# A change to a kernel

A Trainium2 kernel in raw Bass. Each change is traced through the code before it is run; then its result is given, and at the end why.

## The inputs

The reference program's inputs, by name, type and shape:

~~~text
L0_attn_x: float32 [4, 1024, 128]
L0_attn_Wqkv: float32 [128, 384]
L0_attn_Wproj: float32 [128, 128]
L0_ffn_Wg: float32 [128, 512]
L0_ffn_bg: float32 [512]
L0_ffn_Wu: float32 [128, 512]
L0_ffn_bu: float32 [512]
L0_ffn_Wd: float32 [512, 128]
L0_ffn_bd: float32 [128]
L0_ffn_Wq: float32 [128, 512]
L0_ffn_keys: float32 [4, 64, 2, 64]
L0_ffn_down_embed: float32 [512, 128]
L0_ffn_up_embed: float32 [512, 128]
~~~

## The kernel

This version passes the check below. Parts that the changes do not touch are left out, as marked.

~~~python
import numpy as np
import concourse.bass as bass
from concourse import mybir
from contextlib import ExitStack
F32 = mybir.dt.float32
BF16 = mybir.dt.bfloat16
ALU = mybir.AluOpType
ACT = mybir.ActivationFunctionType
AX = mybir.AxisListType
START = 1
B, T, D = 4, 1024, 128
H, DH = 16, 8
F = 512
NEXP, NKEYS, RH, KPH = 512, 64, 4, 8
HALF = D // 2
P = 128
NT = T // P
CHUNK = 512
NC = T // CHUNK
TPC = CHUNK // P
NF = F // P
PAIRS = H // 2
GROUPS = H // 4
XI = NEXP // NKEYS
TERMS = [(0, 0), (0, 1), (1, 0), (0, 2), (1, 1), (2, 0)]
KQ = len(TERMS) * DH
ROWS = P // 2
SCALE = float(DH) ** -0.5
MASKED = -1.0e30
EPS = 1e-5
NCAND = 20
def max_units(st):
    c, half = st // 2, st % 2
    units = []
    for i in range(c * TPC, (c + 1) * TPC):
        for k0 in range(0, P * (i + 1), CHUNK):
            w = min(CHUNK, P * (i + 1) - k0)
            n = max(1, CHUNK // w)
            units += [(i, k0, w, list(range(h + e, h + 2 * n, 2)))
                      for h in range(half * H // 2, (half + 1) * H // 2, 2 * n) for e in range(2)]
    return units
STAGES_A = 2 * NC
EXP_UNITS = []
# ... lines 44 to 47 left out
UNITS = len(EXP_UNITS)
PRODS = UNITS // 4
CHUNK1 = GROUPS * TPC * 4
STAGE_STARTS = [0, CHUNK1 // 2, CHUNK1, (CHUNK1 + UNITS) // 2]
NRING = 4
NSB = 2
def chunk_of(n):
    return int(n >= CHUNK1)
def last_product(c, g):
    return (0, CHUNK1)[c] // 4 + (g + 1) * (c + 1) * TPC - 1
COPIERS = ("scalar", "vector")
COPIED_BY = {k: "scalar" for k in ("negmaxT", "sim", "down", "gate", "yT")}
COPIED_BY.update({k: "vector" for k in ("max", "xT", "qkv", "parts", "up", "experts", "y", "outT")})
SUMS = [("hidden", c, NF - 1) for c in range(NC)] + [("out", c, NF) for c in range(NC)]
NSUM = len(SUMS)
RETRIEVAL = [("sim", 0), ("top", 1.5), ("cand", 2.5), ("best", 3.5), ("dif", 4.3), ("weights", 5),
             ("zsum", 6.2), ("zinv", 7), ("keep", 9), ("inside", 14), ("clip", 15)]
STAGES = [kind for kind, _ in RETRIEVAL]
PREPARE = ("ln", "xn", "xT", "qkv", "split", "parts", "gate", "up")
EARLY = 14
PHASES = [("A", len(max_units(0)) + EARLY, 0.75), ("P", UNITS, 0.85), ("M", 2 * NC * NF, 1.35)]
MAX_BY = [0, 6, 46, 108]
RETRIEVE_AT = [("M", 9.5, 0), ("A", 5, 0), ("P", 4, 0), ("P", 24, 0), ("P", 46, 0), ("P", 68, 2), ("P", 90, 2),
               ("P", 112, 2)]
EXPERTS_AT = (43, 136)
PREP_AT, PREP_STEP = 92, 10
def build_slots():
    slots = {}
    line, now, begin = [], 0.0, {}
    for phase, steps, length in PHASES:
# ... lines 78 to 81 left out
    total = now
    def put(phase, step, *tasks):
        slots.setdefault((phase, step), []).extend(tasks)
    def put_at(time, *tasks):
        time %= total
        _, phase, k = next((e for e in line if e[0] >= time), line[0])
        put(phase, k, *tasks)
# ... lines 89 to 102 left out
    for n, (phase, start, slack) in enumerate(RETRIEVE_AT):
        for kind, after in RETRIEVAL:
# ... lines 105 to 116 left out
    for c in range(NC):
        for g in range(GROUPS):
            at = 4 * (last_product(c, g) + 1) + 2
            put(*(("P", at) if at < UNITS else ("M", 0)), ("ycopy", c, g))
            put(*(("P", at + 3) if at < UNITS else ("M", 1)), ("y", c, g))
    put("P", CHUNK1 + 10, ("yT", 0))
    for e in range(NF + 1):
        put("P", CHUNK1 + 13 + 2 * e, ("out", 0, e))
        put("M", 4 + e // 3, ("out", 1, e))
    put("P", CHUNK1 + 26, ("outT", 0))
    put("M", 3, ("yT", 1))
    put("M", 8, ("outT", 1))
    put("P", PREP_AT - 20, ("ln",))
    for c in range(NC):
        put("P", PREP_AT - 12 + 4 * c, ("xn", c))
        put("P", PREP_AT - 8 + 4 * c, ("xT", c))
    for n in range(NT + 1):
        at = PREP_AT + PREP_STEP * n
        if n >= 1:
            put("P", at - 2, ("split", n - 1))
        if n < NT:
            put("P", at, ("qkv", n))
        if n >= 1:
            put("P", at + 2, ("parts", n - 1))
    for k in range(NC * NF):
        slots.setdefault(("M", k), []).insert(0, ("gate", k // NF, k % NF))
        slots.setdefault(("M", NC * NF + k), []).insert(0, ("up", k // NF, k % NF))
    return slots
SLOTS = build_slots()
ALONE = [("ln",), ("xn", 0), ("xT", 0), ("xn", 1), ("xT", 1)]
for _n in range(NT + 1):
    if _n < NT:
        ALONE.append(("qkv", _n))
    if _n >= 1:
        ALONE += [("split", _n - 1), ("parts", _n - 1)]
def is_next(phase, t):
    return t[0] in PREPARE or phase == "M" and t[0] in STAGES
class Pass:
    def __init__(self, i, j, base=0, copy_base=None):
        self.i, self.j = i, j
        self.base = base
        self.copy_base = copy_base or {r: 0 for r in COPIERS}
        self.steps = [("P", 0, ALONE)] if i is None else []
        for phase, count, _ in PHASES:
            if i is not None or phase == "M":
                self.steps += [(phase, k, [t for t in SLOTS.get((phase, k), [])
                                           if (j if is_next(phase, t) else i) is not None]) for k in range(count)]
        self.order = [t for _, _, tasks in self.steps for t in tasks if t[0] in COPIED_BY]
        self.ring = {t: k for k, t in enumerate(self.order)}
# ... lines 166 to 168 left out
    def batch(self, phase, t):
        return self.j if is_next(phase, t) else self.i
FIRST = Pass(None, 0)
FULL = Pass(0, 1)
def bases(i):
    return len(FIRST.order) + i * len(FULL.order), {r: FIRST.count[r] + i * FULL.count[r] for r in COPIERS}
def loop_pass(i):
    return Pass(i, i + 1, *bases(i))
LAST = Pass(B - 1, None, *bases(B - 1))
class Steps:
    def __init__(self, engine, sem, per_pass):
        self.engine, self.sem, self.per, self.base, self.n, self.first = engine, sem, per_pass, 0, 0, 0
    def begin(self, p):
        if p.i is not None:
            self.first = self.first or self.n
            self.base = self.first + p.i * self.per
        self.n = 0
    def mark(self, ins):
        ins.then_inc(self.sem, 1)
        self.n += 1
        return self.n
    def need(self, n):
        self.engine.wait_ge(self.sem, START + self.base + n)
    def end(self, p):
        if p.i is not None:
            assert self.n == (self.per if p.j is not None else self.per - self.first), (self.n, self.per, self.first)
def build(nc, x, wqkv, wproj, wg, bg, wu, bu, wd, bd, wq, keys, down, up, rope, out):
    ctx = ExitStack()
    with ctx:
        def sb(name, shape, dt=F32):
            return ctx.enter_context(nc.sbuf_tensor(name, shape, dt))
        def sem(name):
            return ctx.enter_context(nc.semaphore(name))
        parts_dram = nc.dram_tensor("parts_scratch", (2, 3, P, T), BF16, kind="Internal").ap()
        negmax_dram = nc.dram_tensor("negmax_scratch", (2, 2, 3, PAIRS // 2, T), BF16, kind="Internal").ap()
        ident = sb("ident", [P, P])
        identb = sb("identb", [P, P], BF16)
        mask_qk = sb("mask_qk", [P, P], BF16)
        mask_kq = sb("mask_kq", [P, P], BF16)
        rope_sb = sb("rope_sb", [P, 2, NT, DH])
        wqkv_sb = sb("wqkv_sb", [P, 3 * D])
        wproj_sb = sb("wproj_sb", [P, D])
        wg_sb = sb("wg_sb", [P, F])
        wu_sb = sb("wu_sb", [P, F])
        wd_sb = sb("wd_sb", [P, NF, D])
        up_sb = sb("up_sb", [P, NF, D])
        downT = sb("downT", [P, NEXP])
        wsim = sb("wsim", [P, 2, RH, NKEYS])
        bg_sb = sb("bg_sb", [P, NF])
        bu_sb = sb("bu_sb", [P, NF])
        bd_sb = sb("bd_sb", [P, 1])
        half_neg = sb("half_neg", [P, NT])
        eps = sb("eps", [P, NT])
        zero_rows = sb("zero_rows", [3, 1, T], BF16)
        carrier = sb("carrier", [P, 1])
        NPT = 3
        pT = sb("pT", [P, NPT, 4, CHUNK])
        wq_sb = pT[:, 0, 0, :].rearrange("p (h a n) -> p h a n", h=RH, a=2)
        keys_sb = pT[0:NKEYS, 0, 1, :].rearrange("p (h a n) -> p h a n", h=RH, a=2)
        down_sb = pT[:, 0, 2, :].rearrange("p (t d) -> p t d", t=NF)
        wqT = sb("wqT", [P, P])
        keysT = sb("keysT", [P, NKEYS])
        xin = sb("xin", [P, NT, D])
        stats = sb("stats", [P, NT, 6])
        meanvar = sb("meanvar", [P, NT, 2])
        vareps = sb("vareps", [P, NT])
        rstd = sb("rstd", [P, NT])
        xn = sb("xn", [P, NT, D])
        xnT_next = sb("xnT_next", [P, T])
        xnT = sb("xnT", [P, T])
        qk = sb("qk", [P, 2, 2 * H, DH])
        rot_a = sb("rot_a", [P, 2, 2 * H, DH])
        rot_b = sb("rot_b", [P, 2, 2 * H, DH])
        rot = sb("rot", [P, 2 * H, DH])
        rest = sb("rest", [P, 2 * D])
        parts = sb("parts", [P, 2, 3, 2 * D], BF16)
        partsT = sb("partsT", [P, 2, 3, T], BF16)
        qs = sb("qs", [P, PAIRS, T], BF16)
        ks = sb("ks", [P, PAIRS, T], BF16)
        VW = (H - 1) * (DH + 1) + 32
        vaug = sb("vaug", [P, NT, VW])
        vaug_next = sb("vaug_next", [P, NT, VW])
# ... lines 251 to 270 left out
        ND = RH * (KPH + XI + NKEYS)
# ... lines 272 to 275 left out
        exz = sb("exz", [P, RH, XI])
        ssum = sb("ssum", [P, RH, XI, NKEYS])
        wsum = sb("wsum", [P, RH, XI * NKEYS])
        coef4 = wsum
        inside = sb("inside", [P, RH])
        inside1 = sb("inside1", [P, 1])
        clipped = sb("clipped", [P, 1])
        coef = sb("coef", [P, TPC, NEXP])
        hidden_sum = sb("hidden_sum", [P, NC, CHUNK])
        oT = sb("oT", [P, CHUNK])
        xres = sb("xres", [P, TPC, D])
        osb = sb("osb", [P, TPC, D])
        sum_bank = ctx.enter_context(nc.psum_tensor("sum_bank", [P, CHUNK], F32))
        ring = ctx.enter_context(nc.psum_tensor("ring", [P, NRING, CHUNK], F32))
        sbank = ctx.enter_context(nc.psum_tensor("sbank", [P, NSB, CHUNK], F32))
        ybank = ctx.enter_context(nc.psum_tensor("ybank", [P, CHUNK], F32))
        ringb = [ring[:, k, :].bitcast(BF16) for k in range(NRING)]
        weights_loaded = sem("weights_loaded")
        consts_made = sem("consts_made")
        pool_setup = sem("pool_setup")
        setup_filled = sem("setup_filled")
        setup_copied = sem("setup_copied")
        x_loaded = sem("x_loaded")
        res_loaded = sem("res_loaded")
        stats_done = sem("stats_done")
        var_ready = sem("var_ready")
        rstd_ready = sem("rstd_ready")
        xn_ready = sem("xn_ready")
        ring_filled = sem("ring_filled")
        ring_copied_scalar = sem("ring_copied_scalar")
        ring_copied_vector = sem("ring_copied_vector")
        ring_copied = {"scalar": ring_copied_scalar, "vector": ring_copied_vector}
        sum_filled = sem("sum_filled")
        sum_read = sem("sum_read")
        qk_copied = sem("qk_copied")
        rot_ready = sem("rot_ready")
        parts_ready = sem("parts_ready")
        parts_stored = sem("parts_stored")
        parts_loaded = sem("parts_loaded")
        xnT_moved = sem("xnT_moved")
        v_moved = sem("v_moved")
        negmax_ready = sem("negmax_ready")
        negmax_stored = sem("negmax_stored")
        negmax_loaded = sem("negmax_loaded")
        scores_filled = sem("scores_filled")
        probs_ready = sem("probs_ready")
        probs_used = sem("probs_used")
        yT4_ready = sem("yT4_ready")
        dif_ready = sem("dif_ready")
        edif_ready = sem("edif_ready")
# ... lines 326 to 331 left out
        out_stored = sem("out_stored")
        pool_steps = sem("pool_steps")
        dve_steps = sem("dve_steps")
        block = ctx.enter_context(nc.Block())
        x_v = x.rearrange("b (n p) d -> b p n d", p=P)
        o_v = out.rearrange("b (n p) d -> b p n d", p=P)
        NLOAD = 15
        NCONST = 11
        NSTACK = (len(TERMS) * 2 + 1) * 2
        SETUP = [downT[:, t * P:(t + 1) * P] for t in range(NF)]
        for h in range(RH):
            SETUP += [wqT[:, :], keysT[:, :], wsim[:, 0, h, :], wsim[:, 1, h, :]]
        def filled(e, p, t):
            e.wait_ge(ring_filled, START + p.base + p.ring[t] + 1)
        def filled_before(e, p, t=None):
            e.wait_ge(ring_filled, START + p.base + (p.ring[t] + 1 if t else 0))
        def copied(e, p, t):
            e.wait_ge(ring_copied[COPIED_BY[t[0]]], START + p.copy_base[COPIED_BY[t[0]]] + p.nth[t])
        def bank_of(p, t):
            return ring[:, p.ring[t] % NRING, :]
        @block.sync
        def _(sp):
            for dst, src in [
                (wqkv_sb[:, :], wqkv), (wproj_sb[:, :], wproj), (wg_sb[:, :], wg), (wu_sb[:, :], wu),
                (wd_sb[:, :, :], wd.rearrange("(t p) c -> p t c", p=P)),
                (up_sb[:, :, :], up.rearrange("(t p) c -> p t c", p=P)),
                (down_sb[:, :, :], down.rearrange("(t p) c -> p t c", p=P)),
                (wq_sb[:, :, 0, :], wq[:, 0:RH * HALF].rearrange("d (h n) -> d h n", h=RH)),
                (wq_sb[:, :, 1, :], wq[:, RH * HALF:].rearrange("d (h n) -> d h n", h=RH)),
                (keys_sb[:, :, :, :], keys.rearrange("h k a n -> k h a n")),
                (bg_sb[:, :], bg.rearrange("(t p) -> p t", p=P)),
                (bu_sb[:, :], bu.rearrange("(t p) -> p t", p=P)),
                (bd_sb[:, :], bd.rearrange("(p a) -> p a", a=1)),
                (rope_sb[:, 0, :, :], rope[0].rearrange("(n p) d -> p n d", p=P)),
                (rope_sb[:, 1, :, :], rope[1].rearrange("(n p) d -> p n d", p=P)),
            ]:
                sp.dma_start(dst, src, allow_slow_non_contiguous=True).then_inc(weights_loaded, 16)
            for s in (x_loaded, res_loaded, parts_stored, parts_loaded, negmax_stored, negmax_loaded,
                      out_stored, xnT_moved, v_moved):
                sp.sem_inc(s, START)
            def load_rows(dst, batch, n0, n1, loaded):
                sp.dma_start(dst, batch[:, :, n0:n1, :].rearrange("b p n d -> (b p) n d")).then_inc(loaded, 16)
            def run(p, rows, next_rows, out_rows):
                i, j = p.i, p.j
                if j is not None:
                    sp.wait_ge(xn_ready, START + j * NT)
                    load_rows(xin[:, :, :], next_rows, 0, NT, x_loaded)
                if i is not None:
                    sp.wait_ge(ring_copied_vector, START + p.copy_base["vector"])
                    load_rows(xres[:, :, :], rows, 0, TPC, res_loaded)
                    for st in range(STAGES_A):
                        c, half = st // 2, st % 2
                        cols = slice(c * CHUNK, (c + 1) * CHUNK)
                        if st == STAGES_A - 1:
                            copied(sp, p, ("outT", 0))
                            sp.dma_start(out_rows[:, :, 0:TPC, :].rearrange("b p n d -> (b p) n d"), osb[:, :, :])\
                                .then_inc(out_stored, 16)
                            load_rows(xres[:, :, :], rows, TPC, NT, res_loaded)
                        copied(sp, p, ("negmaxT", st))
                        sp.dma_start(negmax_dram[half].rearrange("h s j t -> (h s j) t")[:, cols], negmaxT[:, :])\
                            .then_inc(negmax_stored, 16)
                        sp.wait_ge(negmax_stored, START + (i * STAGES_A + st + 1) * 16)
                        for hh in range(2):
                            r = HALF * hh + KQ
                            sp.dma_start(qs[r:r + 3, half * PAIRS // 2:(half + 1) * PAIRS // 2, cols],
                                         negmax_dram[half, hh][:, :, cols]).then_inc(negmax_loaded, 16)
                if j is not None:
                    filled(sp, p, ("qkv", NT - 1))
                    sp.dma_start(xnT[:, :], xnT_next[:, :]).then_inc(xnT_moved, 16)
                    copied(sp, p, ("parts", NT - 1))
                    for s in range(3):
                        for a in range(2):
                            sp.dma_start(parts_dram[a, s], partsT[:, a, s, :]).then_inc(parts_stored, 16)
                    sp.wait_ge(scores_filled, START + j * UNITS)
                    sp.dma_start(qs[KQ:KQ + 3, :, :], zero_rows[:, :, :].to_broadcast([3, PAIRS, T]))\
                        .then_inc(parts_loaded, 16)
                    sp.wait_ge(parts_stored, START + (j + 1) * (6 * 16))
                    for t, pair in enumerate(TERMS):
                        for a, dst in ((0, qs), (1, ks)):
                            for hh in range(2):
                                src = parts_dram[a, pair[a]].rearrange("(j h d) t -> h d j t", h=2, d=DH)[hh]
                                r = HALF * hh + DH * t
                                sp.dma_start(dst[r:r + DH, :, :], src).then_inc(parts_loaded, 16)
                    for hh in range(1, 2):
                        r = HALF * hh + KQ
                        sp.dma_start(qs[r:r + 3, :, :], zero_rows[:, :, :].to_broadcast([3, PAIRS, T])).then_inc(parts_loaded, 16)
                    sp.wait_ge(probs_used, START + j * PRODS)
                    sp.dma_start(vaug[:, :, :], vaug_next[:, :, :]).then_inc(v_moved, 16)
                if i is not None:
                    copied(sp, p, ("outT", 1))
                    sp.dma_start(out_rows[:, :, TPC:NT, :].rearrange("b p n d -> (b p) n d"), osb[:, :, :])\
                        .then_inc(out_stored, 16)
            run(FIRST, None, x_v[0:1], None)
            with sp.Fori(0, B - 1) as i:
                run(loop_pass(i), x_v[bass.ds(i, 1)], x_v[bass.ds(i + 1, 1)], o_v[bass.ds(i, 1)])
            run(LAST, x_v[B - 1:B], None, o_v[B - 1:B])
            sp.wait_ge(out_stored, START + B * NC * 16)
        @block.gpsimd
        def _(pool):
            g = nc.gpsimd
            for m in (ident, identb, mask_qk, mask_kq):
                g.memset(m[:, :], 0.0).then_inc(pool_setup, 1)
            pool.wait_ge(pool_setup, 4)
            for m in (ident, identb):
                g.affine_select(out=m[:, :], in_=m[:, :], pattern=[[-1, P]], compare_op=ALU.not_equal, fill=1.0,
                                base=0, channel_multiplier=1).then_inc(consts_made, 1)
            g.affine_select(out=mask_qk[:, :], in_=mask_qk[:, :], pattern=[[-1, P]], compare_op=ALU.is_ge,
                            fill=MASKED, base=0, channel_multiplier=1).then_inc(consts_made, 1)
            g.affine_select(out=mask_kq[:, :], in_=mask_kq[:, :], pattern=[[1, P]], compare_op=ALU.is_ge,
                            fill=MASKED, base=0, channel_multiplier=-1).then_inc(consts_made, 1)
            g.memset(half_neg[:, :], -0.5).then_inc(consts_made, 1)
            g.memset(eps[:, :], EPS).then_inc(consts_made, 1)
            g.memset(negmax_pad[:, :, :], 0.0).then_inc(consts_made, 1)
            g.memset(ks[:, :, :], 1.0).then_inc(consts_made, 1)
            g.memset(qs[:, :, :], 0.0).then_inc(consts_made, 1)
            g.memset(zero_rows[:, :, :], 0.0).then_inc(consts_made, 1)
            g.memset(vaug_next[:, :, :], 0.0).then_inc(pool_setup, 1)
            pool.wait_ge(pool_setup, 5)
            g.memset(vheads[:, :, :, DH:DH + 1], 1.0).then_inc(consts_made, 1)
            pool.wait_ge(weights_loaded, 16 * NLOAD)
            pool.wait_ge(consts_made, NCONST)
            for s in (var_ready, rstd_ready, rot_ready, pairs_ready, weighed, coef_ready, pool_steps):
                pool.sem_inc(s, START)
            steps = Steps(pool, pool_steps, 3 * NT)
            def task(p, phase, t):
                kind, n, b = t[0], t[-1] if len(t) == 2 else 0, p.batch(phase, t)
                if kind == "ln":
                    pool.wait_ge(stats_done, START + (b + 1) * NT)
                    pool.wait_ge(xn_ready, START + b * NT)
                    g.tensor_tensor(vareps[:, :], meanvar[:, :, 1], eps[:, :], ALU.add).then_inc(var_ready, 1)
                    pool.wait_ge(var_ready, START + b + 1)
                    g.tensor_tensor(rstd[:, :], vareps[:, :], half_neg[:, :], ALU.pow).then_inc(rstd_ready, 1)
                elif kind == "qkv":
                    pool.wait_ge(qk_copied, START + b * NT + n + 1)
                    pool.wait_ge(parts_ready, START + b * NT + max(n - 1, 0))
                    sin = rope_sb[:, 1, n:n + 1, :].rearrange("p o (e t) -> p o e t", t=2)
                    a2 = qk[:, n % 2, :, :].rearrange("p h (e t) -> p h e t", t=2)
                    b2 = rot_b[:, n % 2, :, :].rearrange("p h (e t) -> p h e t", t=2)
                    for e in range(2):
                        g.tensor_tensor(b2[:, :, :, e], a2[:, :, :, 1 - e],
                                        sin[:, :, :, e].to_broadcast([P, 2 * H, DH // 2]), ALU.mult)\
                            .then_inc(rot_ready, 1)
                elif kind == "sim":
                    copied(pool, p, ("sim", n))
                    pool.wait_ge(kept_ready, START + (b * NT + n) * RH)
                    for h in range(RH):
                        g.tensor_tensor(ssum[:, h, :, :],
                                        sim[:, h, 0:XI].unsqueeze(2).to_broadcast([P, XI, NKEYS]),
                                        sim[:, RH + h:RH + h + 1, :].to_broadcast([P, XI, NKEYS]), ALU.add)\
                            .then_inc(pairs_ready, 1)
                elif kind == "zinv":
                    pool.wait_ge(zinv_ready, START + b * NT + n + 1)
                    k = steps.mark(g.tensor_tensor(
                        exz[:, :, :], edif[:, RH * KPH:RH * (KPH + XI)].rearrange("p (h i) -> p h i", h=RH),
                        zinv[:, :].unsqueeze(2).to_broadcast([P, RH, XI]), ALU.mult))
                    steps.need(k)
                    ey = edif[:, RH * (KPH + XI):].rearrange("p (h j) -> p h j", h=RH)
                    for h in range(RH):
                        g.tensor_tensor(wsum[:, h, :].rearrange("p (i j) -> p i j", i=XI),
                                        exz[:, h, :].unsqueeze(2).to_broadcast([P, XI, NKEYS]),
                                        ey[:, h:h + 1, :].to_broadcast([P, XI, NKEYS]), ALU.mult)\
                            .then_inc(weighed, 1)
                elif kind == "clip":
                    pool.wait_ge(kept_ready, START + (b * NT + n + 1) * RH)
                    k = steps.mark(g.tensor_tensor(coef4[:, 0:2, :], coef4[:, 0:2, :], coef4[:, 2:4, :], ALU.add))
                    steps.need(k)
                    filled_before(pool, p, ("experts", n // TPC - 1, NF - 1) if n >= TPC else None)
                    c = n % TPC
                    pool.wait_ge(clipped_ready, START + b * NT + n + 1)
                    k = steps.mark(g.tensor_tensor(coef[:, c, :], coef4[:, 0, :], coef4[:, 1, :], ALU.add))
                    steps.need(k)
                    g.tensor_tensor(coef[:, c, NEXP - 1:NEXP], coef[:, c, NEXP - 1:NEXP], clipped[:, :], ALU.add)\
                        .then_inc(coef_ready, 1)
                    pool.wait_ge(coef_ready, START + b * NT + n + 1)
            def run(p):
                steps.begin(p)
                for phase, k, tasks in p.steps:
                    for t in tasks:
                        task(p, phase, t)
                steps.end(p)
            run(FIRST)
            with pool.Fori(0, B - 1) as i:
                run(loop_pass(i))
            run(LAST)
        @block.scalar
        def _(act):
            a = nc.scalar
            for n, dst in enumerate(SETUP):
                act.wait_ge(setup_filled, n + 1)
                a.activation(dst, sum_bank[:, 0:dst.shape[-1]], ACT.Copy).then_inc(setup_copied, 1)
            act.wait_ge(weights_loaded, 16 * NLOAD)
            act.wait_ge(consts_made, NCONST)
            for s in (yT4_ready, edif_ready, probs_ready, ring_copied_scalar, sum_read):
                act.sem_inc(s, START)
            def task(p, phase, t):
                kind, b = t[0], p.batch(phase, t)
                if t in p.ring and COPIED_BY[kind] == "scalar":
                    filled(act, p, t)
                    bank = bank_of(p, t)
                if kind == "negmaxT":
                    act.wait_ge(negmax_stored, START + (b * STAGES_A + t[1]) * 16)
                    a.activation(negmaxT[:, :], ringb[p.ring[t] % NRING][0:3 * H // 2, 0:CHUNK], ACT.Copy)\
                        .then_inc(ring_copied_scalar, 1)
                elif kind == "sim":
                    n = t[1]
                    act.wait_ge(dif_ready, START + b * NT + n)
                    act.wait_ge(pairs_ready, START + (b * NT + n) * RH)
                    a.activation(sim[:, :, :], bank.rearrange("p (g k) -> p g k", k=NKEYS), ACT.Copy)\
                        .then_inc(ring_copied_scalar, 1)
                elif kind == "weights":
                    n = t[1]
                    act.wait_ge(dif_ready, START + b * NT + n + 1)
                    act.wait_ge(weighed, START + (b * NT + n) * RH)
                    a.activation(edif[:, :], dif[:, :], ACT.Exp).then_inc(edif_ready, 1)
                elif kind == "ycopy":
                    k = t[1] * GROUPS + t[2]
                    act.wait_ge(probs_used, START + b * PRODS + last_product(t[1], t[2]) + 1)
                    filled_before(act, p, ("y", (k - 1) // GROUPS, (k - 1) % GROUPS) if k else None)
                    a.activation(yT4[:, :], ybank[:, :], ACT.Copy).then_inc(yT4_ready, 1)
                elif kind == "down":
                    a.activation(sexp[:, t[1], t[2], :], bank, ACT.Silu).then_inc(ring_copied_scalar, 1)
                elif kind == "gate":
                    _, c, f = t
                    if p.i is not None:
                        act.wait_ge(sum_filled, START + p.i * NSUM + SUMS.index(("out", c, NF)) + 1)
                    a.activation(sgate[:, c, f, :], bank, ACT.Silu, bias=bg_sb[:, f:f + 1])\
                        .then_inc(ring_copied_scalar, 1)
                elif kind == "yT":
                    a.activation(yT[:, :], bank, ACT.Copy).then_inc(ring_copied_scalar, 1)
                elif t in SUMS and kind == "hidden":
                    act.wait_ge(sum_filled, START + b * NSUM + SUMS.index(t) + 1)
                    a.activation(hidden_sum[:, t[1], :], sum_bank[:, :], ACT.Identity, bias=bd_sb[:, 0:1])\
                        .then_inc(sum_read, 1)
            def exponentials(p, n):
                prod, gr, kt, h, q0 = EXP_UNITS[n]
                act.wait_ge(scores_filled, START + p.i * UNITS + n + 1)
                act.wait_ge(probs_used, START + p.i * PRODS + max(prod + 1 - NPT, 0))
                a.activation(pT[:, prod % NPT, h % 4, q0:CHUNK], sbank[:, n % NSB, q0:CHUNK], ACT.Exp,
                             scale=SCALE).then_inc(probs_ready, 1)
            def run(p):
                for phase, k, tasks in p.steps:
                    if phase == "P" and p.i is not None:
                        exponentials(p, k)
                    for t in tasks:
                        task(p, phase, t)
# ... lines 577 to 581 left out
        def _(dve):
            v = nc.vector
            TOP_STEPS = 1 + 2 * RH + 4 + 2 + RH + 2
# ... lines 585 to 589 left out
            def choose(p, phase, t):
                kind, n, b = t[0], t[1], p.batch(phase, t)
                xs, ys = top[:, 0:RH, :], top[:, RH:2 * RH, :]
                def wide(ap, w):
                    return ap.to_broadcast([P, RH, w])
# ... lines 595 to 608 left out
                elif kind == "best":
                    dve.wait_ge(edif_ready, START + b * NT + n)
                    steps.need(steps.n)
                    o = RH * KPH
# ... lines 613 to 623 left out
                elif kind == "zsum":
                    dve.wait_ge(edif_ready, START + b * NT + n + 1)
                    steps.mark(v.tensor_reduce(zsum[:, :],
                                               edif[:, 0:RH * KPH].rearrange("p (h r) -> p h r", h=RH),
# ... lines 628 to 647 left out
            def prepare(p, b, t):
                kind, n = t[0], t[-1]
                if kind == "ln":
                    dve.wait_ge(x_loaded, START + 16 * (b + 1))
                    for n in range(NT):
                        k = steps.mark(v.bn_stats(stats[:, n, :], xin[:, n, :]))
# ... lines 654 to 664 left out
                elif kind == "xT":
                    dve.wait_ge(xnT_moved, START + 16 * b)
                    filled(dve, p, t)
                    v.tensor_copy(xnT_next[:, n * CHUNK:(n + 1) * CHUNK], bank_of(p, t))\
                        .then_inc(ring_copied_vector, 1)
                elif kind == "qkv":
# ... lines 671 to 675 left out
                    steps.mark(v.tensor_tensor(rot_a[:, n % 2, :, :],
                                               src[:, 0:2 * D].rearrange("p (h d) -> p h d", d=DH),
                                               rope_sb[:, 0, n:n + 1, :].to_broadcast([P, 2 * H, DH]), ALU.mult))
                    dve.wait_ge(v_moved, START + 16 * b)
                    v.tensor_copy(vheads[:, n, :, 0:DH], src[:, 2 * D:3 * D].rearrange("p (h d) -> p h d", d=DH))\
                        .then_inc(ring_copied_vector, 1)
# ... lines 682 to 699 left out
                elif kind == "parts":
                    dve.wait_ge(parts_stored, START + b * (6 * 16))
                    filled(dve, p, t)
                    v.tensor_copy(partsT[:, :, :, n * P:(n + 1) * P].rearrange("p a s t -> p (a s) t"),
                                  ringb[p.ring[t] % NRING][:, 0:6 * P].rearrange("p (a t) -> p a t", t=P))\
                        .then_inc(ring_copied_vector, 1)
            def task(p, phase, t):
                kind, b = t[0], p.batch(phase, t)
                if kind in PREPARE:
                    prepare(p, b, t)
                if kind in STAGES:
                    choose(p, phase, t)
                if kind in ("experts", "y", "outT", "up", "max"):
                    filled(dve, p, t)
                    bank = bank_of(p, t)
                if kind == "experts":
                    copied(dve, p, ("down", t[1], t[2]))
                    v.tensor_tensor(gT[:, t[1], t[2], :], bank, sexp[:, t[1], t[2], :], ALU.mult)\
                        .then_inc(ring_copied_vector, 1)
                elif kind == "y":
                    gr = t[2]
                    wv = bank.rearrange("p (n j d) -> p n j d", n=TPC, j=4)
                    before = t[1] * GROUPS + gr - 1
                    if before >= 0:
                        copied(dve, p, ("y", before // GROUPS, before % GROUPS))
                    k = steps.mark(v.reciprocal(yinv[:, :, :], wv[:, :, :, DH]))
                    steps.need(k)
                    v.tensor_tensor(ytm[:, :, 4 * gr:4 * gr + 4, :], wv[:, :, :, 0:DH],
                                    yinv[:, :, :].unsqueeze(3).to_broadcast([P, TPC, 4, DH]), ALU.mult)\
                        .then_inc(ring_copied_vector, 1)
                elif kind == "outT":
                    c = t[1]
                    dve.wait_ge(res_loaded, START + 16 * (b * NC + c + 1))
                    dve.wait_ge(out_stored, START + 16 * (b * NC + c))
                    v.tensor_tensor(osb[:, :, :], bank.rearrange("p (n d) -> p n d", d=D), xres[:, :, :],
                                    ALU.add).then_inc(ring_copied_vector, 1)
                elif t in SUMS and kind == "out":
                    dve.wait_ge(sum_filled, START + b * NSUM + SUMS.index(t) + 1)
                    v.tensor_tensor(oT[:, :], sum_bank[:, :], hidden_sum[:, t[1], :], ALU.add).then_inc(sum_read, 1)
                elif kind == "up":
                    _, c, f = t
                    copied(dve, p, ("gate", c, f))
                    v.scalar_tensor_tensor(out=hT[:, c, f, :], in0=bank, scalar=bu_sb[:, f:f + 1],
                                           in1=sgate[:, c, f, :], op0=ALU.add, op1=ALU.mult)\
                        .then_inc(ring_copied_vector, 1)
                elif kind == "max":
                    it, k0, w, heads = max_units(t[1])[t[2]]
                    v.tensor_reduce(pmax[:, it, k0 // CHUNK, heads[0]:heads[-1] + 1:2],
                                    bank[:, 0:w * len(heads)].rearrange("p (h w) -> p h w", w=w),
                                    axis=AX.X, op=ALU.max).then_inc(ring_copied_vector, 1)
                elif kind == "negate":
                    negated(p, t[1])
# ... lines 752 to 773 left out
            def run(p):
                steps.begin(p)
                for phase, k, tasks in p.steps:
                    for t in tasks:
                        task(p, phase, t)
                steps.end(p)
            run(FIRST)
            with dve.Fori(0, B - 1) as i:
                run(loop_pass(i))
            run(LAST)
        @block.tensor
        def _(pe):
            t_ = nc.tensor
            pe.wait_ge(weights_loaded, 16 * NLOAD)
            pe.wait_ge(consts_made, NCONST)
            n = 0
            def setup_done(ins):
                nonlocal n
                ins.then_inc(setup_filled, 1)
                n += 1
                pe.wait_ge(setup_copied, n)
            for t in range(NF):
                setup_done(t_.transpose(sum_bank[:, 0:P], down_sb[:, t, :], ident[:, :]))
            for h in range(RH):
                setup_done(t_.transpose(sum_bank[:, 0:P], wq_sb[:, h, :, :].rearrange("p a n -> p (a n)"), ident[:, :]))
                setup_done(t_.transpose(sum_bank[:, 0:NKEYS], keys_sb[:, h, :, :].rearrange("k a n -> k (a n)"), ident[0:NKEYS, 0:NKEYS]))
                for s in range(2):
                    r = slice(HALF * s, HALF * (s + 1))
                    setup_done(t_.matmul(sum_bank[:, 0:NKEYS], wqT[r, :], keysT[r, :], start=True, stop=True))
            for s in (ring_filled, sum_filled, scores_filled, probs_used):
                pe.sem_inc(s, START)
            def tokens(c):
                return slice(c * CHUNK, (c + 1) * CHUNK)
            def task(p, phase, t):
                kind, b = t[0], p.batch(phase, t)
                if kind in ("hidden", "out"):
                    c, e = t[1:]
                    last = next(u for u in SUMS if u[:2] == t[:2])
                    if e == 0:
                        pe.wait_ge(sum_read, START + b * NSUM + SUMS.index(last))
                    if t == ("hidden", 0, 0):
                        pe.wait_ge(ring_copied_vector, START + p.copy_base["vector"])
                    if kind == "hidden":
                        pair = (wd_sb[:, e, :], hT[:, c, e, :])
                    elif e == 0:
                        copied(pe, p, ("yT", c))
                        pair = (wproj_sb[:, :], yT[:, :])
                    else:
                        copied(pe, p, ("experts", c, e - 1))
                        pair = (up_sb[:, e - 1, :], gT[:, c, e - 1, :])
                    ins = t_.matmul(sum_bank[:, :], pair[0], pair[1], start=e == 0, stop=t == last)
                    if t == last:
                        ins.then_inc(sum_filled, 1)
                    return
                if t not in p.ring:
# ... lines 829 to 831 left out
                if p.ring[t] < NRING:
                    pe.wait_ge(ring_copied_scalar, START + p.copy_base["scalar"])
                    pe.wait_ge(ring_copied_vector, START + p.copy_base["vector"])
                else:
                    copied(pe, p, p.order[p.ring[t] - NRING])
# ... lines 837 to 840 left out
                if kind == "outT":
                    pe.wait_ge(sum_read, START + b * NSUM + SUMS.index(("out", t[1], NF)) + 1)
                if t == ("gate", 0, 0):
                    pe.wait_ge(xnT_moved, START + 16 * (b + 1))
                if t == ("max", 0, 0):
                    pe.wait_ge(parts_loaded, START + (b + 1) * (NSTACK * 16))
                if kind == "negmaxT":
                    pe.wait_ge(negmax_ready, START + b * STAGES_A + t[1] + 1)
                    for n in range(TPC):
                        ins = t_.transpose(bankb[:, n * P:(n + 1) * P], negmax_pad[:, n, :], identb[:, :])
# ... lines 851 to 857 left out
                elif kind == "y":
                    k = t[1] * GROUPS + t[2]
                    pe.wait_ge(yT4_ready, START + b * NC * GROUPS + k + 1)
                    for n in range(TPC):
                        ins = t_.transpose(bank[:, n * P:(n + 1) * P], yT4[:, n * P:(n + 1) * P], ident[:, :])
# ... lines 863 to 866 left out
                elif kind == "experts":
                    pe.wait_ge(coef_ready, START + b * NT + (t[1] + 1) * TPC)
                    for n in range(TPC):
                        ins = t_.transpose(bank[:, n * P:(n + 1) * P], coef[:, n, t[2] * P:(t[2] + 1) * P],
# ... lines 871 to 874 left out
                elif kind == "xT":
                    pe.wait_ge(xn_ready, START + b * NT + (n + 1) * TPC)
                    for m in range(TPC):
                        ins = t_.transpose(bank[:, m * P:(m + 1) * P], xn[:, n * TPC + m, :], ident[:, :])
# ... lines 879 to 881 left out
                elif kind == "parts":
                    pe.wait_ge(parts_ready, START + b * NT + n + 1)
                    for a in range(2):
                        for s in range(3):
# ... lines 886 to 891 left out
                elif kind == "max":
                    it, k0, w, heads = max_units(t[1])[n]
                    diag = k0 + w == P * (it + 1)
                    for s, h in enumerate(heads):
# ... lines 896 to 898 left out
                        if diag:
                            ins = t_.matmul(bank[:, (s + 1) * w - P:(s + 1) * w], identb[:, :], mask_qk[:, :],
                                            start=False, stop=True)
                ins.then_inc(ring_filled, 1)
            def scores(i, n):
                _, gr, kt, h, q0 = EXP_UNITS[n]
                c = chunk_of(n)
                if n in STAGE_STARTS:
                    pe.wait_ge(negmax_loaded, START + (i * STAGES_A + STAGE_STARTS.index(n) + 1) * 2 * 16)
                pe.wait_ge(probs_ready, START + i * UNITS + max(n - NSB + 1, 0))
                r = slice(HALF * (h % 2), HALF * (h % 2) + ROWS)
                diag = kt >= c * TPC
                ins = t_.matmul(sbank[:, n % NSB, q0:CHUNK], ks[r, h // 2, kt * P:(kt + 1) * P],
                                qs[r, h // 2, c * CHUNK + q0:(c + 1) * CHUNK], start=True, stop=not diag)
                if diag:
                    ins = t_.matmul(sbank[:, n % NSB, q0:q0 + P], identb[:, :], mask_kq[:, :], start=False, stop=True)
                ins.then_inc(scores_filled, 1)
            def values(i, m):
                _, gr, kt, _, q0 = EXP_UNITS[4 * m]
                c = chunk_of(4 * m)
                pe.wait_ge(probs_ready, START + i * UNITS + 4 * (m + 1))
                if m == 0:
                    pe.wait_ge(v_moved, START + 16 * (i + 1))
                if kt == 0:
                    pe.wait_ge(yT4_ready, START + i * NC * GROUPS + c * GROUPS + gr)
                last = kt == (c + 1) * TPC - 1
                for j in range(4):
                    v0 = (4 * gr + j) * (DH + 1)
                    ins = t_.matmul(ybank[32 * j:32 * j + 32, q0:CHUNK], vaug[:, kt, v0:v0 + 32],
                                    pT[:, m % NPT, j, q0:CHUNK], start=kt == 0, stop=last)
                ins.then_inc(probs_used, 1)
            def run(p):
                for phase, k, tasks in p.steps:
                    if phase == "P" and p.i is not None:
                        scores(p.i, k)
                        if k % 4 == 1 and k >= 5:
                            values(p.i, k // 4 - 1)
                    for t in tasks:
                        task(p, phase, t)
                    if phase == "P" and p.i is not None and k == UNITS - 1:
                        values(p.i, PRODS - 1)
            run(FIRST)
            with pe.Fori(0, B - 1) as i:
                run(loop_pass(i))
            run(LAST)
_INS = ['L0_attn_x', 'L0_attn_Wqkv', 'L0_attn_Wproj', 'L0_ffn_Wg', 'L0_ffn_bg', 'L0_ffn_Wu', 'L0_ffn_bu', 'L0_ffn_Wd',
        'L0_ffn_bd', 'L0_ffn_Wq', 'L0_ffn_keys', 'L0_ffn_down_embed', 'L0_ffn_up_embed']
def rope_table():
    inv = np.float32(1.0) / np.float32(10000.0) ** (np.arange(0, DH, 2, dtype=np.float32) / np.float32(DH))
    angle = np.arange(T, dtype=np.float32)[:, None] * inv[None, :].astype(np.float32)
    cos = np.repeat(np.cos(angle), 2, axis=-1)
    sin = np.repeat(np.sin(angle), 2, axis=-1) * np.tile(np.array([-1.0, 1.0], np.float32), DH // 2)
    return np.stack([cos, sin]).astype(np.float32)
def kernel(**inputs):
    import concourse.bacc as bacc
    from concourse.bass_utils import run_bass_kernel_spmd
    nc = bacc.Bacc("TRN2", target_bir_lowering=False, num_devices=1)
    arrays = {f"in_{n}": np.ascontiguousarray(inputs[n]) for n in _INS}
    arrays["rope_table"] = rope_table()
    args = [nc.dram_tensor(n, a.shape, mybir.dt.from_np(a.dtype), kind="ExternalInput").ap()
            for n, a in arrays.items()]
    out = nc.dram_tensor("out_0", (B, T, D), F32, kind="ExternalOutput").ap()
    build(nc, *args, out)
    return run_bass_kernel_spmd(nc, [arrays], core_ids=[0]).results[0]["out_0"]
~~~

## The check

Each version is built for the chip and then run in the instruction-level simulator with its race detector on. The run must end, and the outputs must be finite and agree with the reference within bounds. A version can fail by a data race, a semaphore race, a deadlock, NaN or inf, wrong values, a read of memory that it has not written, or a refusal by the build. The simulator fills memory that was never written with NaN and refuses most reads of bytes that still belong to an earlier tile.

## Change 1, to the kernel above

~~~diff
--- before.py
+++ after.py
@@ -138,9 +138,8 @@
             put("P", at, ("qkv", n))
         if n >= 1:
             put("P", at + 2, ("parts", n - 1))
-    for k in range(NC * NF):
-        slots.setdefault(("M", k), []).insert(0, ("gate", k // NF, k % NF))
-        slots.setdefault(("M", NC * NF + k), []).insert(0, ("up", k // NF, k % NF))
+    for k, t in enumerate((kind, c, f) for c in range(NC) for kind in ("gate", "up") for f in range(NF)):
+        slots.setdefault(("M", k), []).insert(0, t)
     return slots
 SLOTS = build_slots()
 ALONE = [("ln",), ("xn", 0), ("xT", 0), ("xn", 1), ("xT", 1)]
@@ -219,7 +218,9 @@
         bd_sb = sb("bd_sb", [P, 1])
         half_neg = sb("half_neg", [P, NT])
         eps = sb("eps", [P, NT])
-        zero_rows = sb("zero_rows", [3, 1, T], BF16)
+        NPAD = ROWS - KQ
+        pad_rows = sb("pad_rows", [NPAD, 2, T], BF16)
+        zero_rows = pad_rows[0:3, 0:1, :]
         carrier = sb("carrier", [P, 1])
         NPT = 3
         pT = sb("pT", [P, NPT, 4, CHUNK])
@@ -293,6 +294,7 @@
         weights_loaded = sem("weights_loaded")
         consts_made = sem("consts_made")
         pool_setup = sem("pool_setup")
+        pads_stored = sem("pads_stored")
         setup_filled = sem("setup_filled")
         setup_copied = sem("setup_copied")
         x_loaded = sem("x_loaded")
@@ -351,6 +353,10 @@
             return ring[:, p.ring[t] % NRING, :]
         @block.sync
         def _(sp):
+            for s in (x_loaded, res_loaded, parts_stored, parts_loaded, negmax_stored, negmax_loaded,
+                      out_stored, xnT_moved, v_moved):
+                sp.sem_inc(s, START)
+            sp.dma_start(xin[:, :, :], x_v[0]).then_inc(x_loaded, 16)
             for dst, src in [
                 (wqkv_sb[:, :], wqkv), (wproj_sb[:, :], wproj), (wg_sb[:, :], wg), (wu_sb[:, :], wu),
                 (wd_sb[:, :, :], wd.rearrange("(t p) c -> p t c", p=P)),
@@ -366,14 +372,18 @@
                 (rope_sb[:, 1, :, :], rope[1].rearrange("(n p) d -> p n d", p=P)),
             ]:
                 sp.dma_start(dst, src, allow_slow_non_contiguous=True).then_inc(weights_loaded, 16)
-            for s in (x_loaded, res_loaded, parts_stored, parts_loaded, negmax_stored, negmax_loaded,
-                      out_stored, xnT_moved, v_moved):
-                sp.sem_inc(s, START)
+            sp.wait_ge(consts_made, NCONST)
+            for k, dst in ((0, qs), (1, ks)):
+                for hh in range(2):
+                    r = HALF * hh + KQ
+                    sp.dma_start(dst[r:r + NPAD, :, :], pad_rows[:, k:k + 1, :].to_broadcast([NPAD, PAIRS, T]))\
+                        .then_inc(pads_stored, 16)
+            sp.wait_ge(pads_stored, 16 * 4)
             def load_rows(dst, batch, n0, n1, loaded):
                 sp.dma_start(dst, batch[:, :, n0:n1, :].rearrange("b p n d -> (b p) n d")).then_inc(loaded, 16)
             def run(p, rows, next_rows, out_rows):
                 i, j = p.i, p.j
-                if j is not None:
+                if i is not None and j is not None:
                     sp.wait_ge(xn_ready, START + j * NT)
                     load_rows(xin[:, :, :], next_rows, 0, NT, x_loaded)
                 if i is not None:
@@ -442,11 +452,9 @@
             g.memset(half_neg[:, :], -0.5).then_inc(consts_made, 1)
             g.memset(eps[:, :], EPS).then_inc(consts_made, 1)
             g.memset(negmax_pad[:, :, :], 0.0).then_inc(consts_made, 1)
-            g.memset(ks[:, :, :], 1.0).then_inc(consts_made, 1)
-            g.memset(qs[:, :, :], 0.0).then_inc(consts_made, 1)
-            g.memset(zero_rows[:, :, :], 0.0).then_inc(consts_made, 1)
-            g.memset(vaug_next[:, :, :], 0.0).then_inc(pool_setup, 1)
-            pool.wait_ge(pool_setup, 5)
+            for k in range(2):
+                g.memset(pad_rows[:, k, :], float(k)).then_inc(consts_made, 1)
+            g.memset(vaug_next[:, :, H * (DH + 1):VW], 0.0).then_inc(consts_made, 1)
             g.memset(vheads[:, :, :, DH:DH + 1], 1.0).then_inc(consts_made, 1)
             pool.wait_ge(weights_loaded, 16 * NLOAD)
             pool.wait_ge(consts_made, NCONST)
@@ -786,20 +794,23 @@
             t_ = nc.tensor
             pe.wait_ge(weights_loaded, 16 * NLOAD)
             pe.wait_ge(consts_made, NCONST)
-            n = 0
-            def setup_done(ins):
-                nonlocal n
+            def setup_step(n):
+                if n > 0:
+                    pe.wait_ge(setup_copied, n)
+                if n < NF:
+                    ins = t_.transpose(sum_bank[:, 0:P], down_sb[:, n, :], ident[:, :])
+                else:
+                    h, k = (n - NF) // 4, (n - NF) % 4
+                    if k == 0:
+                        ins = t_.transpose(sum_bank[:, 0:P], wq_sb[:, h, :, :].rearrange("p a n -> p (a n)"),
+                                           ident[:, :])
+                    elif k == 1:
+                        ins = t_.transpose(sum_bank[:, 0:NKEYS], keys_sb[:, h, :, :].rearrange("k a n -> k (a n)"),
+                                           ident[0:NKEYS, 0:NKEYS])
+                    else:
+                        r = slice(HALF * (k - 2), HALF * (k - 1))
+                        ins = t_.matmul(sum_bank[:, 0:NKEYS], wqT[r, :], keysT[r, :], start=True, stop=True)
                 ins.then_inc(setup_filled, 1)
-                n += 1
-                pe.wait_ge(setup_copied, n)
-            for t in range(NF):
-                setup_done(t_.transpose(sum_bank[:, 0:P], down_sb[:, t, :], ident[:, :]))
-            for h in range(RH):
-                setup_done(t_.transpose(sum_bank[:, 0:P], wq_sb[:, h, :, :].rearrange("p a n -> p (a n)"), ident[:, :]))
-                setup_done(t_.transpose(sum_bank[:, 0:NKEYS], keys_sb[:, h, :, :].rearrange("k a n -> k (a n)"), ident[0:NKEYS, 0:NKEYS]))
-                for s in range(2):
-                    r = slice(HALF * s, HALF * (s + 1))
-                    setup_done(t_.matmul(sum_bank[:, 0:NKEYS], wqT[r, :], keysT[r, :], start=True, stop=True))
             for s in (ring_filled, sum_filled, scores_filled, probs_used):
                 pe.sem_inc(s, START)
             def tokens(c):
@@ -935,6 +946,12 @@
                             values(p.i, k // 4 - 1)
                     for t in tasks:
                         task(p, phase, t)
+                        if p is FIRST and phase == "P" and t in p.ring:
+                            setup_step(p.ring[t])
+                    if p is FIRST and phase == "P":
+                        for n in range(len([t for t in tasks if t in p.ring]), len(SETUP)):
+                            setup_step(n)
+                        pe.wait_ge(setup_copied, len(SETUP))
                     if phase == "P" and p.i is not None and k == UNITS - 1:
                         values(p.i, PRODS - 1)
             run(FIRST)
~~~

### Trace

1. The hunks in diff order.
 - `build_slots`: "gate" and "up" now alternate by chunk over phase M; this touches ring order, `sgate` and `hT`.
 - Buffers: `zero_rows` becomes a view of the new `pad_rows` [16, 2, 1024] bf16.
 - Semaphores: `pads_stored` is new.
 - Sync, start: the START increments move first, and batch 0 of `xin` is loaded before the weights.
 - Sync, after the weights: wait for `consts_made`, four pad DMAs into `qs`/`ks`, wait for 64.
 - Sync `run`: FIRST no longer loads `xin`.
 - GpSimd: the memsets of `ks`, `qs` and `zero_rows` go; `pad_rows` is set, and only the tail of `vaug_next`.
 - Tensor: setup becomes `setup_step(n)`, run inside FIRST's phase P, on `sum_bank`, `setup_filled`, `setup_copied`.

2. Gate/up order. With NC = 2 and NF = 4 there are 16 entries: M0..3 gate chunk 0, M4..7 up chunk 0, M8..11 gate chunk 1, M12..15 up chunk 1. Each `up(c, f)` follows its `gate(c, f)`. Does a gate wait for a sum issued later? ScalarE's gate (1,0) waits for the sum `("out", 1, 4)`, which is issued at M 4 + 4//3 = M5, now before M8. Chunk 0's sum comes from phase P. The "hidden" reads of `hT` are guarded by `ring_copied_vector` at the previous pass's total. Up (0,0) writes `hT` from M4 instead of M8. Any aliasing of `hT` and `sgate` is in left-out lines and stays open.

3. Pads. KQ = 48 and ROWS = 64, so NPAD = 16, with destinations 48..63 and 112..127. Who writes rows 0..47 and 64..111 now that the memsets are gone? The TERMS loop writes `r = HALF * hh + DH * t` for t = 0..5, eight rows each, all pairs and all T, in both `qs` and `ks`. That is exactly the remainder. `max(0,0)` waits for `parts_loaded` at 26·16, and the DMAs number 1 + 24 + 1 = 26. The pad DMAs share one semaphore, but the wait is for all 4·16, which is the full count that the Trainium skill's DMA page requires. The later zero-row DMA into 48..50 follows that wait on the same issuer. The broadcast is on the source only, and the partition stays in dim 0. These rows are covered.

4. Constant count. NCONST is 11. The new increments are four affine selects, `half_neg`, `eps`, `negmax_pad` (7), two `pad_rows` (9), the `vaug_next` tail (10) and `vheads` (11). The count matches. The tail covers columns 16·9 = 144 up to VW = 15·9 + 32 = 167. `vheads` is defined in left-out lines; its indices [token tile, head, DH + 1] fit columns 0..143, with column 8 of each head set here and 0..7 by VectorE's "qkv". On that reading the dropped `pool_setup` wait of 5 is not needed.

5. First load of x. `x_v[0]` is [128, 8, 128], like `xin`. `x_loaded` goes 1, then 17, and "ln" for b = 0 waits for 1 + 16 = 17. Loop pass i loads batch i + 1 after `xn_ready` reaches 1 + (i + 1)·8, giving 16 more each time. LAST loads nothing. No reader of `xin` precedes the first load, so the lost wait guarded no data. `pad_rows` adds 2 KiB per partition over the old buffer; the total cannot be formed because buffer lines are left out.

6. Setup indices. FIRST's ring entries in phase P are xT 0 and 1, qkv 0..7, parts 0..7: indices 0..17. SETUP has 4 + 4·4 = 20 entries, so the trailing range gives 18 and 19. Step 0 transposes `down_sb` tile 0. Step 10 has h = 1, k = 2, reads rows 0..63 and waits for `setup_copied` 10, so both operand copies of head 1 are done. Step 19 has h = 3, k = 3 and rows 64..127. Each write of `sum_bank` waits for every earlier copy. `wsim` is complete at the wait for 20, before phase M. Indices and data hazards hold.

7. When can TensorE reach step 0? The new call stands after the task:
 `task(p, phase, t)` and then `if p is FIRST and phase == "P" and t in p.ring: setup_step(p.ring[t])`.
 The first ring task in ALONE is `("xT", 0)`, index 0. Before its transposes, the printed code of `task` has
 `if p.ring[t] < NRING:` and `pe.wait_ge(ring_copied_scalar, START + p.copy_base["scalar"])`.
 FIRST is `Pass(None, 0)`, so `copy_base` is 0 for each copier. The needed value is START + 0 = 1, and the semaphore begins at 0. Who raises it to 1?

8. The START value comes from ScalarE, whose block no hunk changes. Its order is:
 `for n, dst in enumerate(SETUP):` with `act.wait_ge(setup_filled, n + 1)` and a copy; then the weight and constant waits; then `for s in (yT4_ready, edif_ready, probs_ready, ring_copied_scalar, sum_read): act.sem_inc(s, START)`.
 ScalarE therefore first needs `setup_filled` >= 1, and 20 before it leaves the loop. Only `setup_step` increments `setup_filled`, first in `setup_step(0)`, after TensorE's `("xT", 0)`.

9. Can anything break the cycle? Other increments of `ring_copied_scalar` are attached to ScalarE tasks, all later than its setup loop. TensorE's waits sit in its own instruction stream ahead of the setup transpose, so the transpose is never issued. VectorE can finish "ln" and `("xn", 0)` but cannot supply that value. The left-out lines 829 to 831 lie before the `if` at function level; the printed wait applies to index 0. In the old code all 20 steps ran before any `task`, so ScalarE left its loop and raised the value. Here TensorE holds at `ring_copied_scalar` 0 of 1 and ScalarE at `setup_filled` 0 of 1, on every schedule.

10. Weighing. Pads, counts, the x load and the setup indices close on printed lines; aliasing of `hT` and the space total are open but show no fault. The cycle of steps 7 to 9 is certain and is met at TensorE's first task, before any phase M work could expose an aliasing problem. The forecast is a deadlock between TensorE and ScalarE at startup.

Verdict before the run: it deadlocks (chance of passing: 3 in 100).

### Result

The version deadlocked.

~~~text
DeadlockException: Deadlock detected!
simulate(): machine quiescent with 18 timeline(s) still parked — deadlock:
  core 0 I-3105: parked on SemWait { wait: SyncWait { sync_type: semaphore, id: 112, ant_name: Some("ring_filled"), wait_mode: sem_ge_imm, wait_value: Some(2), wait_reg: None }, receive_overhead_ns: 7 }
  core 0 I-348: parked on SemWait { wait: SyncWait { sync_type: semaphore, id: 117, ant_name: Some("qk_copied"), wait_mode: sem_ge_imm, wait_value: Some(2), wait_reg: None }, receive_overhead_ns: 8 }
  core 0 I-6076: parked on SemWait { wait: SyncWait { sync_type: semaphore, id: 113, ant_name: Some("ring_copied_scalar"), wait_mode: sem_ge_imm, wait_value: Some(1), wait_reg: None }, receive_overhead_ns: 12 }
  core 0 I-84: parked on SemWait { wait: SyncWait { sync_type: semaphore, id: 112, ant_name: Some("ring_filled"), wait_mode: sem_ge_imm, wait_value: Some(17), wait_reg: None }, receive_overhead_ns: 0 }
  core 0 I-938: parked on SemWait { wait: SyncWait { sync_type: semaphore, id: 104, ant_name: Some("setup_filled"), wait_mode: sem_ge_imm, wait_value: Some(1), wait_reg: None }, receive_overhead_ns: 8 }
[cut]
~~~

## Trying a fix

Steps 7 to 9 of the trace found this. The cut message shows TensorE's first ring wait, `ring_copied_scalar` >= 1, and ScalarE's first setup wait, `setup_filled` >= 1. The waits for `ring_filled` 2 and 17 and `qk_copied` 2 follow. ScalarE must give the START count before its setup copies.

~~~diff
--- before.py
+++ after.py
@@ -525,4 +525,5 @@
         def _(act):
             a = nc.scalar
+            act.sem_inc(ring_copied_scalar, START)
             for n, dst in enumerate(SETUP):
                 act.wait_ge(setup_filled, n + 1)
@@ -530,5 +531,5 @@
             act.wait_ge(weights_loaded, 16 * NLOAD)
             act.wait_ge(consts_made, NCONST)
-            for s in (yT4_ready, edif_ready, probs_ready, ring_copied_scalar, sum_read):
+            for s in (yT4_ready, edif_ready, probs_ready, sum_read):
                 act.sem_inc(s, START)
             def task(p, phase, t):
~~~

TensorE can pass ("xT", 0) and issue `setup_step(0)`, and no ScalarE ring copy falls in FIRST's phase P, so the cycle is gone. The early count implies no finished setup copies, but TensorE waits for `setup_copied` 20 before phase M. Counts and space stay the same. The remaining risk is a fault that the deadlock hid, likely only through left-out aliases of `hT` or `sgate` under the new gate and up order. Chance of passing: 86 in 100.

The patched version passed the check.

The run confirms that the early `ring_copied_scalar` count ends the deadlock; the patched version was not run on a chip. It cures the fault and keeps the overlap and every part of the change. "ScalarE must give the START count" is too strong: an engine not held by the setup copies could raise it as well. The clean run reported no fault through the aliases that the forecast feared in left-out lines.

## Why change 1 failed

An initial count that one engine awaits must not stand, in the raising engine's stream, behind a wait that only later work of the first engine can meet. This comes from the code: an engine's stream stops at a wait that is not met. Before the change, all 20 setup steps ran ahead of any TensorE task, so ScalarE left its loop first. The Trainium skill's page on hangs names unsatisfiable semaphore waits as a cause, so a chip would hang too (not run).

The trace in hindsight. The forecast was right, by the real cause; steps 7 to 9 decided it, and they hold. The recount agrees on 11 constants, 26 stack loads, 18 ring entries and 20 setup steps. Step 4 rested on the left-out definition of `vheads`. Step 9 rested on the indentation around the left-out lines just before the ring wait. Steps 2 and 5 left the aliasing of `hT` and the space total open. The patched version keeps the new gate/up order, pads and early load, and it passed, which settles those doubts for the check. The trace named no second fault, and the run showed none.

To carry over. When setup work on one engine is moved behind its first regular waits, trace who makes each awaited initial increment, and check that this engine does not first wait for the setup work that was moved.
